# A change to a kernel

A Trainium2 kernel in raw Bass. Each change is traced through the code before it is run; then its result is given, and at the end why.

## The inputs

From the reference program:

~~~python
kernel_name = 'mk_dlrm_tower_d1_rec_r8_456d15'
~~~

The reference program's inputs, by name, type and shape:

~~~text
dense_ctx: float32 [2048, 16]
ids: int32 [2048, 39]
tbl_0: float32 [1000, 16]
tbl_1: float32 [1000, 16]
tbl_2: float32 [12500, 16]
tbl_3: float32 [1000, 16]
tbl_4: float32 [12500, 16]
tbl_5: float32 [1250, 16]
tbl_6: float32 [1000, 16]
tbl_7: float32 [12500, 16]
tbl_8: float32 [1000, 16]
tbl_9: float32 [125000, 16]
tbl_10: float32 [125000, 16]
tbl_11: float32 [12500, 16]
tbl_12: float32 [12500, 16]
tbl_13: float32 [125000, 16]
tbl_14: float32 [125000, 16]
tbl_15: float32 [125000, 16]
tbl_16: float32 [1250, 16]
tbl_17: float32 [1000, 16]
tbl_18: float32 [12500, 16]
tbl_19: float32 [12500, 16]
tbl_20: float32 [1000, 16]
tbl_21: float32 [1250, 16]
tbl_22: float32 [125000, 16]
tbl_23: float32 [1250, 16]
tbl_24: float32 [1250, 16]
tbl_25: float32 [12500, 16]
tbl_26: float32 [1000, 16]
tbl_27: float32 [125000, 16]
tbl_28: float32 [125000, 16]
tbl_29: float32 [1000, 16]
tbl_30: float32 [125000, 16]
tbl_31: float32 [125000, 16]
tbl_32: float32 [1250, 16]
tbl_33: float32 [1250, 16]
tbl_34: float32 [1000, 16]
tbl_35: float32 [125000, 16]
tbl_36: float32 [1000, 16]
tbl_37: float32 [125000, 16]
tbl_38: float32 [1000, 16]
W_top1: float32 [208, 512]
b_top1: float32 [512]
W_top2: float32 [512, 256]
b_top2: float32 [256]
W_top3: float32 [256, 1]
L0_rec_W0: float32 [128, 1521]
L0_rec_b0: float32 [128]
L0_rec_W1: float32 [128, 2496]
L0_rec_b1: float32 [128]
~~~

## The kernel

This version passes the check below. Parts that the changes do not touch are left out, as marked.

~~~python
from collections import namedtuple
from contextlib import ExitStack
import concourse.bass as bass
import numpy as np
from concourse import mybir
F32 = mybir.dt.float32
F32R = mybir.dt.float32r
I32 = mybir.dt.int32
ALU = mybir.AluOpType
ACT = mybir.ActivationFunctionType
AX_X = mybir.AxisListType.X
P = 128
B, F, D = 2048, 39, 16
H1, OUT = 64, 128
TILES = B // P
HALVES = 2
DH = D // HALVES
COLS = P * DH
BANK = 512
NBANK = COLS // BANK
GROUPS = 3
P0 = GROUPS * F
SHIFT_BASE_STEP = [(0, 1), (3, 1), (6, 1), (0, 0), (17, 0)]
NX = len(SHIFT_BASE_STEP)
X_ORDER = (3, 0, 1, 2, 4)
LEFT = (NX, NX)
LEFT_PARTS = [(h, q) for h in range(HALVES) for q in range(NBANK)]
LEFT_ROWS = P // len(LEFT_PARTS)
LEFT_BASE, LEFT_APART = 18, 4
SPARE, SPARE_STEP = 10, 2
SPARE_FROM = {0: 19, 1: 20, 2: 21, 3: 0, 4: 1}
ROWS0 = P0 + SPARE
LANDED = 16 * 2
LEFT_LANDED = 16 * 2 * len(LEFT_PARTS)
XROWS = max([b + s * (GROUPS - 1) + F for b, s in SHIFT_BASE_STEP] + [LEFT_ROWS - 2 + LEFT_BASE + LEFT_APART + 1]
            + [f + SPARE_STEP * (SPARE - 1) + 1 for f in SPARE_FROM.values()])
XD = F * D
PIECES = -(-XD // P)
LAST_PIECE = XD - (PIECES - 1) * P
AGAIN = -(-(XROWS - F) * D // P)
assert 0 < AGAIN < PIECES
X_WRITES = 3
HOT_ROWS = 125
HOT = ((1000, 4), (1000, 4), (1000, 4), (1250, 4), (1250, 3))
SIDE = 4
HOT_CHUNKS = [v // HOT_ROWS for v, _ in HOT]
HOT_SIDES = [sides for _, sides in HOT]
HOT_FIELDS = sum(HOT_SIDES)
HOT_AT = [sum(HOT_SIDES[:m]) for m in range(len(HOT))]
HOT_TABLE_AT = [sum(c * n * D for c, n in zip(HOT_CHUNKS[:m], HOT_SIDES)) for m in range(len(HOT))]
HOT_TABLES = sum(c * n * D for c, n in zip(HOT_CHUNKS, HOT_SIDES))
HOT_COUNTS = sorted(set(HOT_CHUNKS))
HOT_COUNT_AT = {c: sum(HOT_COUNTS[:n]) for n, c in enumerate(HOT_COUNTS)}
HOT_TABLE_PARTS = (slice(0, HOT_TABLE_AT[3]), slice(HOT_TABLE_AT[3], HOT_TABLES))
HOT_BATCHES = ((0, 3), (3, 5))
POOLED = F - HOT_FIELDS
FIRST_PIECES = -(-POOLED * D // P)
FIRST_LAST = POOLED * D - (FIRST_PIECES - 1) * P
POOLED_AGAIN = min(XROWS - F, POOLED) * D
HOT_AGAIN = max(0, -(-(XROWS - F - POOLED) // SIDE))
assert all(v == HOT_ROWS * c for (v, _), c in zip(HOT, HOT_CHUNKS)) and HOT_AGAIN <= HOT_BATCHES[0][1]
def field_order(sizes):
    hot = []
    for v, sides in HOT:
        hot += [f for f in range(F) if sizes[f] == v and f not in hot][:sides]
    return [f for f in range(F) if f not in hot] + hot
RY, RX, UY, VX = 4, 5, 16, 8
# ... lines 68 to 71 left out
MOST = 3
S_FREE = ((1, 0, 2), NBANK * 4), ((4, 3), NBANK * 8)
def steps_of(units, split_at):
    return [(units[n - 1] if n - 1 in split_at else None, unit)
            for n, unit in enumerate(units) if n not in split_at]
STEPS0 = [steps_of(units, SPLIT_AT0) for units in UNITS0]
STEPS1 = steps_of(UNITS1, SPLIT_AT1)
def parts(unit):
    return (tuple(range(NBANK)),) if len(unit) * NBANK <= MOST else tuple((q,) for q in range(NBANK))
def granules(steps):
    return [(unit, banks, split) for first, second in steps for unit, split in ((first, True), (second, False))
            if unit is not None for banks in parts(unit)]
REDUCE_AT = 1
FIRST_HOOK = 0
AHEAD = NBANK
NUNIT = 6
SPLIT_BANKS = 9
SPLIT_AT = (0, 3, 6, 0, 3, 5, 7, 3)
WT1_USED, FEAT_USED = 4, 1
HID1, HID2 = 512, 256
M1, M2 = HID1 // P, HID2 // P
QB = B // BANK
TILES_PER_Q = TILES // QB
EMBS, IDS = 2, 3
SMALL = {"hot_counts": sum(HOT_COUNTS), "b0": 1, "b1": 1, "bt1": M1, "bt2": M2, "wt3": M2}
SMALL_AT = {name: sum(list(SMALL.values())[:n]) for n, name in enumerate(SMALL)}
Count = namedtuple("Count", "units plains splits")
def size(steps):
    formed = granules(steps)
    splits = sum(split for _, _, split in formed)
    return Count(len(formed), len(formed) - splits, splits)
def kinds(steps):
    return [split for _, _, split in granules(steps)]
def plus(*counts):
    return Count(*(sum(column) for column in zip(*counts)))
def split_granules(steps):
    return [(n + 1, unit) for n, (unit, _, split) in enumerate(granules(steps)) if split]
def shares_banks(order):
    unit = [unit for _, unit in split_granules(STEPS1)]
    held = [set(range(at, at + len(one))) for at, one in zip(SPLIT_AT, unit)]
    return max((n for n in range(order) if held[n] & held[order]), default=None)
C0, C1 = size(STEPS0[0]), size(STEPS1)
assert size(STEPS0[1]) == C0
PROLOGUE = Count(0, 0, 0)
L0_ODD = C0
L1_EVEN = plus(C0, C0)
L0_EVEN = L1_LAST = plus(C0, C0, C1)
L1_ODD = plus(C0, C0, C1, C0)
FIRST_L1, FIRST_L0_ODD = C0, plus(C0, C1)
PER_TILE = plus(C0, C0, C1, C1)
assert PER_TILE.units % NUNIT == 0 and C0.splits == 0 and C1.splits == len(SPLIT_AT)
ALL = plus(*[PER_TILE] * TILES)
def before(i, turn):
    return Count(*(i * per + at for per, at in zip(PER_TILE, turn)))
def products_of(steps, split):
    return sorted(pair for step in steps for pair in (step[0] if split else step[1]) or ())
PLAIN0 = products_of(STEPS0[0], False)
PLAIN1, SPLIT1 = products_of(STEPS1, False), products_of(STEPS1, True)
def interaction_kernel(nc, *, dense_t, ids, hot_ids, hot_tables, small, tables, w0_plain, w1_plain, w1_split,
                       wt1, wt2, ident, out):
    with ExitStack() as ctx:
        def sb(name, shape, dt=F32):
            return ctx.enter_context(nc.sbuf_tensor(name, shape, dt))
        def ps(name, shape):
            return ctx.enter_context(nc.psum_tensor(name, shape, F32))
        def sem(name):
            return ctx.enter_context(nc.semaphore(name))
        x_dram = nc.dram_tensor("x_rows", [TILES, XD + AGAIN * P, P], F32, kind="ExternalOutput").ap()
        ident_sb = sb("ident_sb", [P, P])
        ids_ring = sb("ids_ring", [P, IDS, F], I32)
        emb = [sb(f"emb{n}", [P, XD]) for n in range(EMBS)]
        x_stage = sb("x_stage", [P, PIECES, P])
        head_tiles = sb("x_tiles", [P, NX, COLS])
        x_tiles = head_tiles[0:P0]
        x_rows0 = head_tiles[0:ROWS0]
        left_tiles = sb("left_tiles", [P, 2, BANK])
        s_tiles = sb("s_tiles", [P, RX, COLS])
        t_tiles = sb("t_tiles", [P, HALVES, RY, COLS])
        unit_ring = sb("unit_ring", [P, NUNIT, MOST, BANK])
        high_ring = sb("high_ring", [P, SPLIT_BANKS, BANK], F32R)
        low_ring = sb("low_ring", [P, SPLIT_BANKS, BANK], F32R)
        hidden = sb("hidden", [H1, COLS])
        direct0 = sb("direct0", [P, COLS])
        direct1 = sb("direct1", [P, HALVES, COLS])
        w0_sb = sb("w0_sb", [P, len(PLAIN0), OUT])
        w1_sb = sb("w1_sb", [P, len(PLAIN1), OUT])
        w1_high = sb("w1_high", [P, len(SPLIT1), OUT], F32R)
        w1_low = sb("w1_low", [P, len(SPLIT1), OUT], F32R)
        small_sb = sb("small_sb", [P, sum(SMALL.values())])
# ... lines 161 to 173 left out
        ones_sb = t_tiles[0:1, 1].rearrange("p j c -> p (j c)")[:, HOT_FIELDS * P:HOT_FIELDS * P + HOT_ROWS]
        s_room, x_room = (tiles[0:HOT_ROWS].rearrange("p k c -> p (k c)") for tiles in (s_tiles, head_tiles))
        unit_room = units_flat[0:HOT_ROWS, 4 * BANK:]
        one_hot = [part[:, 0:n * c * P].rearrange("p (g c b) -> p g c b", g=n, b=P)
# ... lines 178 to 233 left out
        second_x = [sem(f"second_x{j}") for j in range(NX)]
        s_loaded = [sem(f"s_loaded{k}") for k in range(RX)]
        t_loaded = [[sem(f"t_loaded{h}_{j}") for j in range(RY)] for h in range(HALVES)]
        units_formed = sem("units_formed")
        highs_formed = sem("highs_formed")
        lows_formed = sem("lows_formed")
        plains_used = sem("plains_used")
# ... lines 241 to 265 left out
        CONSTS_LANDED = 16 * len(consts)
        HOT_WRITTEN = 16 * (len(HOT_BATCHES) * SIDE + (SIDE if HOT_AGAIN > 0 else 0) + 1)
        block = ctx.enter_context(nc.Block())
        def x_view(i, h, j):
            base, step = SHIFT_BASE_STEP[j]
            rows = x_dram[i]
            return bass.AP(rows.tensor, rows.offset + base * (D * P) + h * COLS,
                           [[D * P, F], [step * D * P, GROUPS], [1, COLS]])
        def spare_view(i, h, j):
            rows = x_dram[i]
            return bass.AP(rows.tensor, rows.offset + SPARE_FROM[j] * (D * P) + h * COLS,
                           [[SPARE_STEP * D * P, SPARE], [1, COLS]])
        def left_view(i, h, side, q):
            rows = x_dram[i]
            at = rows.offset + h * COLS + q * BANK
            if side == 0:
                return bass.AP(rows.tensor, at, [[D * P, LEFT_ROWS], [1, BANK]])
            return bass.AP(rows.tensor, at + LEFT_BASE * (D * P),
                           [[2 * D * P, LEFT_ROWS // 2], [LEFT_APART * D * P, 2], [1, BANK]])
        def left_rows(n):
            return slice(n * LEFT_ROWS, (n + 1) * LEFT_ROWS)
        def s_view(i, h, k):
            rows = x_dram[i]
            return bass.AP(rows.tensor, rows.offset + k * (D * P) + h * COLS,
                           [[0, UY], [RX * D * P, VX], [1, COLS]])
        def t_view(j):
            return hidden[j:H1:RY, :].unsqueeze(1).broadcast_to([UY, VX, COLS])
        @block.sync
        def _(sp):
# ... lines 295 to 301 left out
            def write_x(i):
                def to(line, count, lines=P):
                    return x_dram[i, line:line + (count - 1) * P + lines].rearrange("(t p) b -> p t b", p=lines)
                whole, again = to(0, PIECES - 1), to(XD, AGAIN)
                last = to((PIECES - 1) * P, 1, LAST_PIECE)
                sp.wait_ge(x_staged, i + 1)
                sp.dma_start(whole, x_stage[:, 0:PIECES - 1, :]).then_inc(x_written, 16)
                sp.dma_start(last, x_stage[0:LAST_PIECE, PIECES - 1:PIECES, :]).then_inc(x_written, 16)
                sp.dma_start(again, x_stage[:, 0:AGAIN, :]).then_inc(x_written, 16)
            def load_x(i, h, last_use):
                written = i * (16 * X_WRITES) + 16 * X_WRITES
                views = [x_view(i, h, j) for j in range(NX)]
                spares = [spare_view(i, h, j) for j in range(NX)]
                lefts = [(n, side, left_view(i, part, side, q)) for n, (part, q) in enumerate(LEFT_PARTS)
                         for side in range(2)] if h == 0 else []
                sp.wait_ge(units_formed, last_use)
                sp.wait_ge(x_written, written)
                for j in X_ORDER:
                    sp.dma_start(x_tiles[:, j, :], views[j]).then_inc(x_loaded[j], 16)
                    sp.dma_start(head_tiles[P0:ROWS0, j, :], spares[j]).then_inc(x_loaded[j], 16)
                for n, side, view in lefts:
                    sp.dma_start(left_tiles[left_rows(n), side, :], view).then_inc(left_loaded, 16)
            def write_first_x():
                def to(line, count, lines=P):
                    return x_dram[0, line:line + (count - 1) * P + lines].rearrange("(t p) b -> p t b", p=lines)
                whole = FIRST_PIECES - 1
                sp.wait_ge(x_staged, 1)
                sp.dma_start(to(0, whole), x_stage[:, 0:whole, :]).then_inc(x_written, 16)
                sp.dma_start(to(whole * P, 1, FIRST_LAST), x_stage[0:FIRST_LAST, whole:whole + 1, :])\
                    .then_inc(x_written, 16)
                sp.wait_ge(x_written, 16 * X_WRITES)
                sp.wait_ge(hot_written, HOT_WRITTEN)
            def load_first_x():
                for j in X_ORDER:
                    sp.dma_start(x_tiles[:, j, :], x_view(0, 0, j)).then_inc(x_loaded[j], 16)
            def load_second_x():
                for j in X_ORDER:
                    tile = spare_right if j == NX - 1 else spare_head[:, j, :]
                    sp.dma_start(tile[0:P0, :], x_view(0, 1, j)).then_inc(second_x[j], 16)
                    sp.dma_start(tile[P0:ROWS0, :], spare_view(0, 1, j)).then_inc(second_x[j], 16)
            def load_s(i, h, done=None, turn=None):
                views = [s_view(i, h, k) for k in range(RX)]
                for ks, formed in S_FREE:
                    if turn is not None:
                        sp.wait_ge(units_formed, before(done, turn).units + formed)
                    for k in ks:
                        sp.dma_start(s_tiles[:, k, :], views[k]).then_inc(s_loaded[k], 16)
            def load_second_s(ks, formed):
                sp.wait_ge(units_formed, FIRST_L1.units + formed)
                for k in ks:
                    sp.dma_start(s_tiles[:, k, :], s_view(0, 1, k)).then_inc(s_loaded[k], 16)
            def load_t(i, h):
                sp.wait_ge(hidden_ready, 2 * i + h + 1)
                for j in range(RY):
                    sp.dma_start(t_tiles[:, h, j, :], t_view(j)).then_inc(t_loaded[h][j], 16)
            write_first_x()
            load_first_x()
            sp.wait_ge(x_loaded[X_ORDER[3]], LANDED)
            load_s(0, 0)
            load_t(0, 0)
            sp.wait_ge(feat_zeroed, 1)
            load_second_x()
            sp.dma_start(feat_b[0:D, :], dense_t).then_inc(dense_in, 16)
            write_x(1)
            load_x(1, 0, FIRST_L1.units)
            load_second_s(*S_FREE[0])
            load_t(0, 1)
            load_second_s(*S_FREE[1])
            load_x(1, 1, L1_ODD.units)
            load_t(1, 0)
            load_s(1, 0, 0, L1_ODD)
            write_x(2)
            def tile(i):
                load_x(i + 1, 0, before(i, L1_EVEN).units)
                load_t(i, 1)
                load_s(i, 1, i, L1_EVEN)
                load_x(i + 1, 1, before(i, L1_ODD).units)
                load_t(i + 1, 0)
                load_s(i + 1, 0, i, L1_ODD)
            tile(1)
            with sp.Fori(2, TILES - 1) as i:
                write_x(i + 1)
                tile(i)
            i = TILES - 1
            load_t(i, 1)
            load_s(i, 1, i, L1_EVEN)
            sp.wait_ge(units_formed, before(TILES - 1, L1_EVEN).units)
            sp.dma_start(wt1_sb, wt1).then_inc(head_weights_in, 16)
            sp.dma_start(wt2_sb, wt2).then_inc(head_weights_in, 16)
            sp.wait_ge(y_ready, 1)
            sp.dma_start(out.rearrange("(q b) o -> q (b o)", q=QB), y_sb).then_inc(y_out, 16)
            sp.wait_ge(y_out, 16)
        @block.gpsimd
        def _(pool):
            def gather(i):
                pool.sem_inc(gather_begun, 1)
                for f in range(F if i > 0 else POOLED):
                    nc.gpsimd.indirect_dma_start(
                        out=emb[i % EMBS][:, f * D:(f + 1) * D], out_offset=None, in_=tables[f],
                        in_offset=bass.IndirectOffsetOnAxis(ap=ids_ring[:, i % IDS, f:f + 1], axis=0),
                    ).then_inc(gathered[i % EMBS], 16)
            pool.wait_ge(first_ids_in, 16)
            for i in range(TILES):
                if i >= EMBS:
                    pool.wait_ge(x_transposed, i - EMBS + 1)
                if i > 0:
                    pool.wait_ge(ids_in, i * 16)
# ... lines 409 to 412 left out
        def _(pe):
            def transpose_x(rows):
                pe.sem_inc(transpose_begun, 1)
                for t in range(PIECES):
                    lines = P if t < PIECES - 1 else LAST_PIECE
                    last = nc.tensor.transpose(ps_x[0:lines, t * P:(t + 1) * P], rows[:, t * P:t * P + lines],
                                               ident_sb[:])
                last.then_inc(x_transposed, 1)
            def transpose_first(rows):
                pe.sem_inc(transpose_begun, 1)
                pe.wait_ge(hot_formed, HOT_AT[2])
                for t in range(FIRST_PIECES):
                    lines = P if t < FIRST_PIECES - 1 else FIRST_LAST
                    last = nc.tensor.transpose(ps_x[0:lines, t * P:(t + 1) * P], rows[:, t * P:t * P + lines],
                                               ident_sb[:])
                last.then_inc(x_transposed, 1)
            def spread_ids():
                pe.wait_ge(ones_ready, 1)
                for m, sides in enumerate(HOT_SIDES):
                    if m in (0, 2):
                        pe.wait_ge(hot_row_ready, m // 2 + 1)
                    nc.tensor.matmul(hot_numbers[m], ones_sb, hot_row[:, HOT_AT[m] * P:(HOT_AT[m] + sides) * P],
                                     start=True, stop=True).then_inc(hot_spread, 1)
            def take_hot():
                for m, (chunks, sides) in enumerate(zip(HOT_CHUNKS, HOT_SIDES)):
# ... lines 438 to 449 left out
                    mm.then_inc(hot_taken, 1)
            def keep_busy(count):
                for _ in range(count):
                    nc.tensor.matmul(ps_1[:, 0:BANK], ident_sb[:], w1_sb[:, 0:BANK // OUT, :], start=True, stop=True)
            def left_part(slot):
                weights = w0_sb[:, PLAIN0.index(LEFT), :]
                for n, (h, q) in enumerate(LEFT_PARTS):
                    rows = left_rows(n)
                    mm = nc.tensor.matmul(ps_0[h][:, q * BANK:(q + 1) * BANK], weights[rows], unit_ring[rows, slot, 0, :],
                                          start=(h == 1), stop=(h == 0))
                mm.then_inc(plains_used, 1)
            def plain(acc, granule, weights, order, slot, rows, first, last):
                unit, banks, _ = granule
                if unit == [LEFT]:
                    left_part(slot)
                    return
                for n, pair in enumerate(unit):
                    for at, q in enumerate(banks):
                        mm = nc.tensor.matmul(acc[:, q * BANK:(q + 1) * BANK], weights[0:rows, order.index(pair), :],
                                              unit_ring[0:rows, slot, n * len(banks) + at, :],
                                              start=(first and n == 0), stop=(last and n == len(unit) - 1))
                mm.then_inc(plains_used, 1)
            def split(acc, granule, high, low, order, at, last):
                unit, (q,), _ = granule
                for n, pair in enumerate(unit):
                    passes = ((high, high_ring), (low, high_ring), (high, low_ring))
                    for m, (weights, ring) in enumerate(passes):
                        mm = nc.tensor.matmul(acc[:, q * BANK:(q + 1) * BANK], weights[:, order.index(pair), :],
                                              ring[:, at + n, :], start=False,
                                              stop=(last and n == len(unit) - 1 and m == 2))
                mm.then_inc(splits_used, 1)
            def layer(acc, steps, rows, weights, orders, done, turn, split_first=False, hook=None, hook_at=0, begun_before=False):
                whole, high, low = weights
                splits = formed = 0
                for step, (split_unit, plain_unit) in enumerate(steps):
                    end = step == len(steps) - 1
# ... lines 486 to 489 left out
                    def plain_part(n, last):
                        pe.wait_ge(units_formed, done.units + (formed + n + 1))
                        plain(acc, part[n], whole, orders[0], (turn.units + formed + n) % NUNIT, rows,
                              step == 0 and not begun_before, last)
                    def split_part(n, last):
                        pe.wait_ge(lows_formed, done.splits + (begun + n + 1))
                        split(acc, part[n], high, low, orders[1], SPLIT_AT[begun + n], last)
                    if not of_split:
                        for n in of_plain:
                            plain_part(n, end)
                    elif end and split_first:
                        for n in of_split:
                            split_part(n, False)
                        for n in of_plain:
                            plain_part(n, True)
                    else:
                        for n, m in zip(of_plain, of_split):
                            plain_part(n, False)
                            split_part(m, end)
                    formed += len(part)
                    splits += len(of_split)
                    if step == hook_at and hook is not None:
                        hook()
            def layer0(i, turn, h, evacuated=None):
                def right_half_free():
                    if evacuated is not None:
                        pe.wait_ge(l0_evacuated, evacuated)
                layer(ps_0[h], STEPS0[h], ROWS0, (w0_sb, None, None), (PLAIN0, None), before(i, turn), turn,
                      hook=right_half_free if h == 0 else None, hook_at=len(STEPS0[h]) - 2, begun_before=(h == 1))
            def layer1(i, turn, split_first=False, hook=None, hook_at=0):
                layer(ps_1, STEPS1, P, (w1_sb, w1_high, w1_low), (PLAIN1, SPLIT1), before(i, turn), turn,
                      split_first, hook, hook_at)
            spread_ids()
            take_hot()
            pe.wait_ge(consts_in, CONSTS_LANDED)
            pe.wait_ge(gathered[0], 16 * POOLED)
            transpose_first(emb[0])
            pe.wait_ge(weights_summed, 1)
            pe.wait_ge(weights_split, 1)
            def as_x_arrives():
                for j in X_ORDER[:3]:
                    pe.wait_ge(x_loaded[j], LANDED)
                    keep_busy(2)
            as_x_arrives()
            layer0(0, PROLOGUE, 0)
            keep_busy(4)
            pe.wait_ge(t_loaded[0][0], 16)
            keep_busy(3)
            def layer0_odd(i, turn=L0_ODD):
                layer0(i, turn, 1)
            def layer1_even(i, turn=L1_EVEN, hook=None, hook_at=0):
                pe.wait_ge(l1_evacuated, i * HALVES + 1)
                layer1(i, turn, hook=hook, hook_at=hook_at)
            def layer0_even(i):
                pe.wait_ge(l0_evacuated, i * HALVES + 1)
                layer0(i, L0_EVEN, 0, i * HALVES + 2)
            def layer1_odd(i, turn=L1_ODD, split_first=False, hook=None, hook_at=0):
                pe.wait_ge(l1_evacuated, i * HALVES + 2)
                layer1(i, turn, split_first, hook, hook_at)
            def next_x(i, n, count):
                pe.wait_ge(x_staged, i)
                pe.wait_ge(gathered[n], count)
                transpose_x(emb[n])
            layer1_even(0, FIRST_L1, hook=lambda: next_x(1, 1, 16 * F), hook_at=FIRST_HOOK)
            layer0_odd(0, FIRST_L0_ODD)
            layer0_even(0)
            layer1_odd(0)
            next_x(2, 0, 16 * (POOLED + F))
            layer0_odd(1)
            layer1_even(1)
            layer0_even(1)
            layer1_odd(1)
            next_x(3, 1, 2 * 16 * F)
            layer0_odd(2)
            layer1_even(2)
            layer0_even(2)
            layer1_odd(2)
            with pe.Fori(0, (TILES - 1 - 3) // EMBS) as turn:
                for n in range(EMBS):
                    i = turn * EMBS + (n + 3)
                    next_x(i + 1, n, turn * (16 * F) + 16 * (2 * F + (POOLED if n == 0 else F)))
                    layer0_odd(i)
                    layer1_even(i)
                    layer0_even(i)
                    layer1_odd(i)
            i = TILES - 1
            layer0_odd(i)
            layer1_even(i)
            layer1_odd(i, L1_LAST, split_first=True)
            def three_passes(out, high, low, moving_high, moving_low, first, last):
                nc.tensor.matmul(out, high, moving_high, start=first, stop=False)
                nc.tensor.matmul(out, low, moving_high, start=False, stop=False)
                return nc.tensor.matmul(out, high, moving_low, start=False, stop=last)
            def head1(q):
                pe.wait_ge(feat_lows_formed, 2 * (q + 1))
                for m in range(M1):
                    if q > 0:
                        pe.wait_ge(h1_ready, M1 * (q - 1) + m + 1)
                    part = slice(m * P, (m + 1) * P)
                    for kt in range(2):
                        mm = three_passes(head_banks[m], wt1_high[:, kt, part], wt1_low[:, kt, part],
                                          feat_high[:, kt, :], feat_low[:, kt, :], kt == 0, kt == 1)
                    mm.then_inc(h1_summed, 1)
            def head2(q):
                if q > 0:
                    pe.wait_ge(h2_ready, M2 * q)
                for kt in range(M1):
                    pe.wait_ge(h1_lows_formed, M1 * q + kt + 1)
                    for m in range(M2):
                        part = slice(m * P, (m + 1) * P)
                        mm = three_passes(head_banks[M1 + m], wt2_high[:, kt, part], wt2_low[:, kt, part],
                                          h1_high[:, kt, :], h1_low[:, kt, :], kt == 0, kt == M1 - 1)
                    mm.then_inc(h1_used, 1)
            def head3():
                for kt in range(M2):
                    for q in range(QB):
                        pe.wait_ge(h2_ready, M2 * q + kt + 1)
                        at = q * (P // QB)
                        mm = nc.tensor.matmul(head_banks[M1 + M2][at:at + 1, :], wt3_sb[:, kt:kt + 1],
                                              h2_sb[:, q, kt, :], start=(kt == 0), stop=(kt == M2 - 1))
                        if kt == M2 - 1:
                            mm.then_inc(y_summed, 1)
# ... lines 612 to 623 left out
        def _(act):
            def stage_x(i):
                act.wait_ge(x_transposed, i + 1)
                whole = (PIECES - 1) * P
                nc.scalar.activation(x_stage[:, 0:PIECES - 1, :].rearrange("p t b -> p (t b)"), ps_x[:, 0:whole],
                                     ACT.Copy)
                nc.scalar.activation(x_stage[0:LAST_PIECE, PIECES - 1, :], ps_x[0:LAST_PIECE, whole:whole + P],
                                     ACT.Copy).then_inc(x_staged, 1)
            def prepare_hot():
                act.wait_ge(hot_ids_in, 16)
                middle = HOT_AT[2] * P
                for part in (slice(0, middle), slice(middle, HOT_FIELDS * P)):
                    nc.scalar.activation(hot_row[:, part], hot_ids_sb[:, part], ACT.Copy).then_inc(hot_row_ready, 1)
            def write_hot(batch):
                begin, end = HOT_BATCHES[batch]
                act.wait_ge(hot_staged, batch + 1)
                def lines(line, count):
                    rows = x_dram[0]
                    return bass.AP(rows.tensor, rows.offset + line * P, [[P, D], [SIDE * D * P, count], [1, P]])
# ... lines 643 to 650 left out
            def stage_hot(batch):
                begin, end = HOT_BATCHES[batch]
                act.wait_ge(hot_taken, end)
                for g in range(SIDE):
                    rows = slice(g * 32, g * 32 + D)
                    count = sum(sides > g for sides in HOT_SIDES[begin:end])
                    last = nc.scalar.activation(hot_stage[rows, begin * P:(begin + count) * P],
                                                hot_ps[batch][rows, 0:count * P], ACT.Copy)
                last.then_inc(hot_staged, 1)
            def stage_first():
                whole = (FIRST_PIECES - 1) * P
                act.wait_ge(x_transposed, 1)
                nc.scalar.activation(x_stage[:, 0:FIRST_PIECES - 1, :].rearrange("p t b -> p (t b)"),
                                     ps_x[:, 0:whole], ACT.Copy)
                nc.scalar.activation(x_stage[0:FIRST_LAST, FIRST_PIECES - 1, :], ps_x[0:FIRST_LAST, whole:whole + P],
                                     ACT.Copy).then_inc(x_staged, 1)
            def write_first_again():
                def to(line, count, lines=P):
                    return x_dram[0, line:line + (count - 1) * P + lines].rearrange("(t p) b -> p t b", p=lines)
                whole = POOLED_AGAIN // P
                rest = POOLED_AGAIN - whole * P
                act.wait_ge(x_staged, 1)
                act.dma_start(to(XD, whole), x_stage[:, 0:whole, :]).then_inc(x_written, 16)
                act.dma_start(to(XD + whole * P, 1, rest), x_stage[0:rest, whole:whole + 1, :]).then_inc(hot_written, 16)
                act.wait_ge(x_written, 16 * X_WRITES)
                act.wait_ge(hot_written, HOT_WRITTEN)
            def load_first_x():
                for j in X_ORDER:
                    act.dma_start(head_tiles[P0:ROWS0, j, :], spare_view(0, 0, j)).then_inc(x_loaded[j], 16)
                act.wait_ge(x_loaded[X_ORDER[2]], LANDED)
                for n, (h, q) in enumerate(LEFT_PARTS):
                    for side in range(2):
                        act.dma_start(left_tiles[left_rows(n), side, :], left_view(0, h, side, q))\
                            .then_inc(left_loaded, 16)
            def highs1(i, turn, which):
                done = before(i, turn)
                for order, (formed, unit) in list(enumerate(split_granules(STEPS1)))[which]:
                    shared = shares_banks(order)
                    free = done.splits if shared is None else done.splits + (shared + 1)
                    at = slice(SPLIT_AT[order], SPLIT_AT[order] + len(unit))
                    act.wait_ge(units_formed, done.units + formed)
                    if not isinstance(free, int) or free > 0:
                        act.wait_ge(splits_used, free)
                    nc.scalar.activation(high_ring[:, at, :],
                                         unit_ring[:, (turn.units + formed - 1) % NUNIT, 0:len(unit), :],
                                         ACT.Copy).then_inc(highs_formed, 1)
            def move_sums0(i):
                act.wait_ge(sums0, i + 1)
                nc.scalar.activation(feat_b[H1:P, bass.ds(i * P, P)], direct0_sums[0:H1, :],
                                     ACT.Copy).then_inc(sums0_moved, 1)
            def evacuate0(i, turn, tile, h):
                for j in range(RY):
                    if h == 1:
                        act.wait_ge(t_loaded[0][j], (tile + 1) * 16)
                    elif not (isinstance(tile, int) and tile == 0):
                        act.wait_ge(t_loaded[1][j], tile * 16)
                act.wait_ge(plains_used, before(i, turn).plains + C0.plains)
                nc.scalar.activation(hidden[0:H1, :], ps_0[h][0:H1, :], ACT.Relu, bias=b0_sb[0:H1]).then_inc(hidden_ready, 1)
                if h == 0 and not (isinstance(tile, int) and tile == 0):
                    act.wait_ge(sums0, tile)
                nc.scalar.activation(direct0[h * H1:(h + 1) * H1, :].rearrange("p (b d) -> p d b", d=DH), ps_0[h][H1:P, :].rearrange("p (d b) -> p d b", d=DH),
                                     ACT.Relu, bias=b0_sb[H1:P]).then_inc(l0_evacuated, 1)
            def evacuate1(i, turn, h):
                if turn == L1_LAST:
                    act.wait_ge(plains_used, before(i, turn).plains + C1.plains)
                else:
                    act.wait_ge(splits_used, before(i, turn).splits + C1.splits)
                if h == 0 and not (isinstance(i, int) and i == 0):
                    act.wait_ge(sums1, i)
                nc.scalar.activation(direct1[:].rearrange("p h c -> p (h c)").rearrange("p (b d) -> p d b", d=D)[:, h * DH:(h + 1) * DH, :], ps_1[:].rearrange("p (d b) -> p d b", d=DH),
                                     ACT.Relu, bias=b1_sb).then_inc(l1_evacuated, 1)
            act.sem_inc(l1_evacuated, 1)
            prepare_hot()
            stage_hot(0)
            write_hot(0)
            act.wait_ge(consts_in, CONSTS_LANDED)
            nc.scalar.activation(w1_high[:], w1_split_in, ACT.Copy).then_inc(weights_high, 1)
            stage_hot(1)
            write_hot(1)
            stage_first()
            write_first_again()
            load_first_x()
            evacuate0(0, PROLOGUE, 0, 0)
            def next_x(i):
                act.wait_ge(x_written, i * (16 * X_WRITES))
                stage_x(i)
            def tile(i):
                next_x(i + 1)
                highs1(i, L1_EVEN, slice(0, AHEAD))
                evacuate0(i, L0_ODD, i, 1)
                highs1(i, L1_EVEN, slice(AHEAD, None))
                move_sums0(i)
                evacuate1(i, L1_EVEN, 0)
                highs1(i, L1_ODD, slice(0, AHEAD))
                evacuate0(i, L0_EVEN, i + 1, 0)
                highs1(i, L1_ODD, slice(AHEAD, None))
                evacuate1(i, L1_ODD, 1)
            staged_at = AHEAD * (FIRST_HOOK + 2)
            highs1(0, FIRST_L1, slice(0, staged_at))
            stage_x(1)
            highs1(0, FIRST_L1, slice(staged_at, None))
            evacuate1(0, FIRST_L1, 0)
            evacuate0(0, FIRST_L0_ODD, 0, 1)
            highs1(0, L1_ODD, slice(0, AHEAD))
            evacuate0(0, L0_EVEN, 1, 0)
            move_sums0(0)
            highs1(0, L1_ODD, slice(AHEAD, None))
            evacuate1(0, L1_ODD, 1)
            tile(1)
            with act.Fori(2, TILES - 1) as i:
                tile(i)
            i = TILES - 1
            highs1(i, L1_EVEN, slice(0, AHEAD))
            evacuate0(i, L0_ODD, i, 1)
            highs1(i, L1_EVEN, slice(AHEAD, None))
            move_sums0(i)
            evacuate1(i, L1_EVEN, 0)
            highs1(i, L1_LAST, slice(None))
            def feat_highs(q):
                act.wait_ge(sums0_joined, TILES_PER_Q * (q + 1))
                act.wait_ge(sums1, TILES_PER_Q * (q + 1))
                if q == 0:
                    act.wait_ge(splits_used, ALL.splits - FEAT_USED)
                else:
                    act.wait_ge(h1_summed, M1 * q)
                for kt, feat in enumerate((feat_a, feat_b)):
                    nc.scalar.activation(feat_high[:, kt, :], feat[:, q * BANK:(q + 1) * BANK],
                                         ACT.Copy).then_inc(feat_highs_formed, 1)
            def take1(q):
                for m in range(M1):
                    act.wait_ge(h1_summed, M1 * q + m + 1)
                    if q > 0:
                        act.wait_ge(h1_lows_formed, M1 * (q - 1) + m + 1)
                    nc.scalar.activation(h1_sb[:, m, :], head_banks[m], ACT.Relu,
                                         bias=bt1_sb[:, m:m + 1]).then_inc(h1_ready, 1)
                    act.wait_ge(h1_ready, M1 * q + m + 1)
                    if q > 0:
                        act.wait_ge(h1_used, M1 * (q - 1) + m + 1)
                    nc.scalar.activation(h1_high[:, m, :], h1_sb[:, m, :], ACT.Copy).then_inc(h1_highs_formed, 1)
            def take2(q):
                act.wait_ge(h1_used, M1 * (q + 1))
                for m in range(M2):
                    nc.scalar.activation(h2_sb[:, q, m, :], head_banks[M1 + m], ACT.Relu,
                                         bias=bt2_sb[:, m:m + 1]).then_inc(h2_ready, 1)
            act.wait_ge(splits_used, ALL.splits - WT1_USED)
            act.wait_ge(head_weights_in, 32)
# ... lines 797 to 800 left out
            nc.scalar.activation(wt2_high, wt2_sb, ACT.Copy).then_inc(wt2_high_ready, 1)
            evacuate1(i, L1_LAST, 1)
            for q in range(QB):
                take1(q)
# ... lines 805 to 808 left out
        def _(dve):
            def form_left(slot):
                nc.vector.tensor_tensor(unit_ring[:, slot, 0, :], left_tiles[:, 0, :], left_tiles[:, 1, :],
                                        ALU.mult).then_inc(units_formed, 1)
            def form(out, granule, left, right):
                unit, banks, _ = granule
                cols = slice(banks[0] * BANK, (banks[-1] + 1) * BANK)
                def operand(tiles, indices):
                    if set(indices) == {NX - 1} and tiles is spare:
                        if len(indices) == 1:
                            return spare_right[0:ROWS0, cols].rearrange("p (q c) -> p q c", c=BANK)
                        return spare_right[0:ROWS0, cols].unsqueeze(1).broadcast_to([ROWS0, len(indices), BANK])
                    if len(indices) == 1:
                        return tiles[:, indices[0], cols].rearrange("p (q c) -> p q c", c=BANK)
                    if len(set(indices)) == 1:
                        one = tiles[:, indices[0], cols].unsqueeze(1)
                        return one.broadcast_to([one.shape[0], len(indices), BANK])
                    return tiles[:, indices[0]:indices[-1] + 1, cols]
                nc.vector.tensor_tensor(out[:, 0:len(unit) * len(banks), :], operand(left, [a for a, _ in unit]),
                                        operand(right, [b for _, b in unit]), ALU.mult).then_inc(units_formed, 1)
            def layer(steps, rows, left, right, done, turn, previous, arrived, between=(), reduce_at=REDUCE_AT):
                recent = kinds(previous)
                plains = splits = formed = lows = 0
                def slot_free():
                    last = recent[-NUNIT:]
                    if len(last) < NUNIT:
                        return
                    if last[0]:
                        dve.wait_ge(lows_formed, done.splits + (splits - sum(last[1:])))
                    else:
                        dve.wait_ge(plains_used, done.plains + (plains - (NUNIT - 1 - sum(last[1:]))))
                for step, (split_unit, plain_unit) in enumerate(steps):
                    whole = []
                    for granule in granules([(split_unit, plain_unit)]):
                        unit, _, is_split = granule
                        arrived(unit)
                        slot_free()
                        slot = unit_ring[0:rows, (turn.units + formed) % NUNIT]
                        if unit == [LEFT]:
                            form_left((turn.units + formed) % NUNIT)
                        else:
                            form(slot, granule, left, right)
                        formed += 1
                        recent.append(is_split)
                        if is_split:
# ... lines 854 to 857 left out
                        if whole:
                            at = slice(SPLIT_AT[lows], SPLIT_AT[lows] + len(split_unit))
                            dve.wait_ge(highs_formed, done.splits + (lows + 1))
                            nc.vector.tensor_tensor(low_ring[0:rows, at, :], whole.pop(0),
                                                    high_ring[0:rows, at, :].bitcast(F32),
                                                    ALU.subtract).then_inc(lows_formed, 1)
                            lows += 1
                    if step >= reduce_at and step - reduce_at < len(between):
                        for work in between[step - reduce_at]:
                            work()
            def layer0(i, turn, tile, h, previous=STEPS1):
                waited = set()
                first = isinstance(tile, int) and tile == 0
                second = first and h == 1
                nth = 1 if first else tile * HALVES + h
                def arrived(unit):
                    if unit == [LEFT]:
                        dve.wait_ge(left_loaded, (tile + 1) * LEFT_LANDED)
                        return
                    for j in sorted({j for pair in unit for j in pair} - waited):
                        if second:
                            dve.wait_ge(second_x[j], LANDED)
                        else:
                            dve.wait_ge(x_loaded[j], nth * LANDED)
                        waited.add(j)
                tiles = spare if second else x_rows0
                layer(STEPS0[h], ROWS0, tiles, tiles, before(i, turn), turn, previous, arrived)
            def layer1(i, turn, h, between=(), previous=None, reduce_at=REDUCE_AT):
                waited = set()
                if previous is None:
                    previous = STEPS1 + STEPS0[1 - h]
                def arrived(unit):
                    for k, j in unit:
                        if ("s", k) not in waited:
                            dve.wait_ge(s_loaded[k], (i * HALVES + h + 1) * 16)
                        if ("t", j) not in waited:
                            dve.wait_ge(t_loaded[h][j], (i + 1) * 16)
                        waited.update((("s", k), ("t", j)))
                layer(STEPS1, P, s_tiles, t_tiles[:, h], before(i, turn), turn, previous,
                      arrived, between, reduce_at)
            def sum0(i):
                dve.wait_ge(l0_evacuated, i * HALVES + 2)
                if not (isinstance(i, int) and i == 0):
                    dve.wait_ge(sums0_joined, i)
                nc.vector.tensor_reduce(direct0_sums[:],
                                        direct0[:].rearrange("p (b d) -> p b d", d=DH), AX_X,
                                        ALU.add).then_inc(sums0, 1)
            def sum1(i):
                dve.wait_ge(l1_evacuated, i * HALVES + 3)
                nc.vector.tensor_reduce(feat_a[:, bass.ds(i * P, P)],
                                        direct1[:].rearrange("p h c -> p (h c)").rearrange("p (b d) -> p b d", d=D),
                                        AX_X, ALU.add).then_inc(sums1, 1)
            def sums_of(before_last, last):
                return (((lambda: sum1(before_last),) if before_last is not None else ()),
                        (lambda: sum0(last),))
            def join_sums0(i):
                dve.wait_ge(sums0_moved, i + 1)
                own = feat_b[H1:P, bass.ds(i * P, P)]
                nc.vector.tensor_tensor(own, own, direct0_sums[H1:P, :], ALU.add).then_inc(sums0_joined, 1)
            def joins_of(i):
                return ((lambda: join_sums0(i),),)
            spare = spare_head[0:ROWS0]
            nc.vector.memset(ones_sb, 1.0).then_inc(ones_ready, 1)
            dve.wait_ge(small_in, 16)
            for m, (chunks, sides) in enumerate(zip(HOT_CHUNKS, HOT_SIDES)):
                counts = hot_counts_sb[:, HOT_COUNT_AT[chunks]:HOT_COUNT_AT[chunks] + chunks]
                dve.wait_ge(hot_spread, m + 1)
                if m >= 3:
                    dve.wait_ge(hot_taken, m - 2)
                for g in range(sides):
                    number = hot_numbers[m][:, g * P:(g + 1) * P].unsqueeze(1)
                    nc.vector.tensor_tensor(one_hot[m][:, g, :, :], number.broadcast_to([HOT_ROWS, chunks, P]),
                                            counts.unsqueeze(2).broadcast_to([HOT_ROWS, chunks, P]),
                                            ALU.is_equal).then_inc(hot_formed, 1)
            dve.wait_ge(consts_in, CONSTS_LANDED)
            nc.vector.tensor_tensor(w0_sb[:], w0_plain_in[:, 0], w0_plain_in[:, 1], ALU.add).then_inc(weights_summed, 1)
            dve.wait_ge(weights_high, 1)
            nc.vector.tensor_tensor(w1_low[:], w1_split_in, w1_high[:].bitcast(F32), ALU.subtract)\
                .then_inc(weights_split, 1)
            nc.vector.memset(feat_b[0:H1, :], 0.0).then_inc(feat_zeroed, 1)
            dve.wait_ge(weights_summed, 1)
            dve.wait_ge(weights_split, 1)
            layer0(0, PROLOGUE, 0, 0, previous=())
            layer1(0, FIRST_L1, 0, previous=STEPS0[0])
            layer0(0, FIRST_L0_ODD, 0, 1)
            layer0(0, L0_EVEN, 1, 0, previous=STEPS1 + STEPS0[1])
            layer1(0, L1_ODD, 1, ((lambda: sum0(0),), (), (lambda: join_sums0(0),)), STEPS0[1] + STEPS0[0], reduce_at=0)
            with dve.Fori(1, TILES - 1) as i:
                layer0(i, L0_ODD, i, 1)
                layer1(i, L1_EVEN, 0, sums_of(i - 1, i))
                layer0(i, L0_EVEN, i + 1, 0)
                layer1(i, L1_ODD, 1, joins_of(i))
            i = TILES - 1
            layer0(i, L0_ODD, i, 1)
            layer1(i, L1_EVEN, 0, sums_of(i - 1, i))
            layer1(i, L1_LAST, 1, joins_of(i), previous=STEPS1)
            def feat_lows(q):
                for kt, feat in enumerate((feat_a, feat_b)):
                    dve.wait_ge(feat_highs_formed, 2 * q + kt + 1)
                    nc.vector.tensor_tensor(feat_low[:, kt, :], feat[:, q * BANK:(q + 1) * BANK],
                                            feat_high[:, kt, :].bitcast(F32),
                                            ALU.subtract).then_inc(feat_lows_formed, 1)
            def h1_lows(q):
                for m in range(M1):
                    dve.wait_ge(h1_highs_formed, M1 * q + m + 1)
                    nc.vector.tensor_tensor(h1_low[:, m, :], h1_sb[:, m, :], h1_high[:, m, :].bitcast(F32),
                                            ALU.subtract).then_inc(h1_lows_formed, 1)
            def take_y():
                dve.wait_ge(y_summed, QB)
                nc.vector.tensor_copy(y_rows, head_banks[M1 + M2]).then_inc(y_ready, 1)
            dve.wait_ge(wt1_high_ready, 1)
            nc.vector.tensor_tensor(wt1_low, wt1_sb, wt1_high.bitcast(F32), ALU.subtract).then_inc(wt1_split, 1)
            feat_lows(0)
            sum1(i)
            dve.wait_ge(wt2_high_ready, 1)
            nc.vector.tensor_tensor(wt2_low, wt2_sb, wt2_high.bitcast(F32), ALU.subtract).then_inc(wt2_split, 1)
            for q in range(QB):
                h1_lows(q)
                if q + 1 < QB:
                    feat_lows(q + 1)
            take_y()
def shifts(j, r):
    base, step = SHIFT_BASE_STEP[j]
    return [(r + base + step * g) % F for g in range(GROUPS)]
def layer0_rows():
    places = []
    for n, (a, b) in enumerate(PLAIN0):
# ... lines 985 to 1006 left out
def layer1_rows():
    pairs = PLAIN1 + SPLIT1
    place = np.full((P, len(pairs)), -1)
    for p in range(P):
        u, v = divmod(p, VX)
        for n, (k, j) in enumerate(pairs):
            if RX * v + k < F:
                place[p, n] = (RY * u + j) * F + RX * v + k
    return place
def rows_or_zero(w, place):
    laid = np.zeros(place.shape + (w.shape[0],), w.dtype)
    laid[place >= 0] = w.T[place[place >= 0]]
    return laid
def lines_of(rows):
    return np.concatenate([rows, np.zeros((P - rows.shape[0], rows.shape[1]), rows.dtype)], axis=0)
def kernel(**inputs):
# ... lines 1023 to 1056 left out
    aps = {name: nc.dram_tensor(name, x.shape, mybir.dt.from_np(x.dtype), kind="ExternalInput").ap()
           for name, x in arrays.items()}
    out = nc.dram_tensor("out_y", (B, 1), F32, kind="ExternalOutput").ap()
# ... lines 1060 to 1065 left out
~~~

## The check

Each version is built for the chip and then run in the instruction-level simulator with its race detector on. The run must end, and the outputs must be finite and agree with the reference within bounds. A version can fail by a data race, a semaphore race, a deadlock, NaN or inf, wrong values, a read of memory that it has not written, or a refusal by the build. The simulator fills memory that was never written with NaN and refuses most reads of bytes that still belong to an earlier tile.

## Change 1, to the kernel above

~~~diff
--- before.py
+++ after.py
@@ -117,7 +117,6 @@
 L1_EVEN = plus(C0, C0)
 L0_EVEN = L1_LAST = plus(C0, C0, C1)
 L1_ODD = plus(C0, C0, C1, C0)
-FIRST_L1, FIRST_L0_ODD = C0, plus(C0, C1)
 PER_TILE = plus(C0, C0, C1, C1)
 assert PER_TILE.units % NUNIT == 0 and C0.splits == 0 and C1.splits == len(SPLIT_AT)
 ALL = plus(*[PER_TILE] * TILES)
@@ -347,7 +346,7 @@
                     for k in ks:
                         sp.dma_start(s_tiles[:, k, :], views[k]).then_inc(s_loaded[k], 16)
             def load_second_s(ks, formed):
-                sp.wait_ge(units_formed, FIRST_L1.units + formed)
+                sp.wait_ge(units_formed, L1_EVEN.units + formed)
                 for k in ks:
                     sp.dma_start(s_tiles[:, k, :], s_view(0, 1, k)).then_inc(s_loaded[k], 16)
             def load_t(i, h):
@@ -357,15 +356,18 @@
             write_first_x()
             load_first_x()
             sp.wait_ge(x_loaded[X_ORDER[3]], LANDED)
-            load_s(0, 0)
+            load_second_x()
+            for k in S_FREE[0][0]:
+                sp.dma_start(s_tiles[:, k, :], s_view(0, 0, k)).then_inc(s_loaded[k], 16)
             load_t(0, 0)
+            for k in S_FREE[1][0]:
+                sp.dma_start(s_tiles[:, k, :], s_view(0, 0, k)).then_inc(s_loaded[k], 16)
+            load_t(0, 1)
             sp.wait_ge(feat_zeroed, 1)
-            load_second_x()
             sp.dma_start(feat_b[0:D, :], dense_t).then_inc(dense_in, 16)
             write_x(1)
-            load_x(1, 0, FIRST_L1.units)
+            load_x(1, 0, C0.units)
             load_second_s(*S_FREE[0])
-            load_t(0, 1)
             load_second_s(*S_FREE[1])
             load_x(1, 1, L1_ODD.units)
             load_t(1, 0)
@@ -532,9 +534,6 @@
                     keep_busy(2)
             as_x_arrives()
             layer0(0, PROLOGUE, 0)
-            keep_busy(4)
-            pe.wait_ge(t_loaded[0][0], 16)
-            keep_busy(3)
             def layer0_odd(i, turn=L0_ODD):
                 layer0(i, turn, 1)
             def layer1_even(i, turn=L1_EVEN, hook=None, hook_at=0):
@@ -550,8 +549,8 @@
                 pe.wait_ge(x_staged, i)
                 pe.wait_ge(gathered[n], count)
                 transpose_x(emb[n])
-            layer1_even(0, FIRST_L1, hook=lambda: next_x(1, 1, 16 * F), hook_at=FIRST_HOOK)
-            layer0_odd(0, FIRST_L0_ODD)
+            layer0_odd(0)
+            layer1_even(0, hook=lambda: next_x(1, 1, 16 * F), hook_at=FIRST_HOOK)
             layer0_even(0)
             layer1_odd(0)
             next_x(2, 0, 16 * (POOLED + F))
@@ -746,14 +745,15 @@
                 highs1(i, L1_ODD, slice(AHEAD, None))
                 evacuate1(i, L1_ODD, 1)
             staged_at = AHEAD * (FIRST_HOOK + 2)
-            highs1(0, FIRST_L1, slice(0, staged_at))
+            highs1(0, L1_EVEN, slice(0, AHEAD))
+            evacuate0(0, L0_ODD, 0, 1)
+            highs1(0, L1_EVEN, slice(AHEAD, staged_at))
             stage_x(1)
-            highs1(0, FIRST_L1, slice(staged_at, None))
-            evacuate1(0, FIRST_L1, 0)
-            evacuate0(0, FIRST_L0_ODD, 0, 1)
+            highs1(0, L1_EVEN, slice(staged_at, None))
+            move_sums0(0)
+            evacuate1(0, L1_EVEN, 0)
             highs1(0, L1_ODD, slice(0, AHEAD))
             evacuate0(0, L0_EVEN, 1, 0)
-            move_sums0(0)
             highs1(0, L1_ODD, slice(AHEAD, None))
             evacuate1(0, L1_ODD, 1)
             tile(1)
@@ -938,10 +938,10 @@
             dve.wait_ge(weights_summed, 1)
             dve.wait_ge(weights_split, 1)
             layer0(0, PROLOGUE, 0, 0, previous=())
-            layer1(0, FIRST_L1, 0, previous=STEPS0[0])
-            layer0(0, FIRST_L0_ODD, 0, 1)
+            layer0(0, L0_ODD, 0, 1, previous=STEPS0[0])
+            layer1(0, L1_EVEN, 0, sums_of(None, 0), previous=STEPS0[0] + STEPS0[1])
             layer0(0, L0_EVEN, 1, 0, previous=STEPS1 + STEPS0[1])
-            layer1(0, L1_ODD, 1, ((lambda: sum0(0),), (), (lambda: join_sums0(0),)), STEPS0[1] + STEPS0[0], reduce_at=0)
+            layer1(0, L1_ODD, 1, joins_of(0), previous=STEPS1 + STEPS0[0])
             with dve.Fori(1, TILES - 1) as i:
                 layer0(i, L0_ODD, i, 1)
                 layer1(i, L1_EVEN, 0, sums_of(i - 1, i))
~~~

### Trace

1. Hunks in diff order.
- `FIRST_L1`, `FIRST_L0_ODD` deleted.
- `load_second_s` waits on `units_formed` at `L1_EVEN.units + formed` (`s_tiles`).
- SP prologue: `load_second_x` (`spare_head`, `spare_right`) moves ahead of the s loads and `feat_zeroed`. The s loads are split around `load_t(0, 0)`, `load_t(0, 1)` comes earlier, and `load_x(1, 0, ...)` waits for `C0.units`.
- PE: seven `keep_busy` matmuls and one `t_loaded` wait go; `layer0_odd(0)` precedes `layer1_even(0)`.
- ACT: `evacuate0(0, L0_ODD, 0, 1)` falls between highs, and `move_sums0(0)` moves earlier.
- DVE: layer0 half 1 precedes layer1 half 0. `sum0(0)` and `join_sums0(0)` follow the steady pattern. The line `layer0(0, L0_EVEN, 1, 0, previous=STEPS1 + STEPS0[1])` is unchanged.

2. Removed names. Every use of `FIRST_L1` and `FIRST_L0_ODD` in printed lines is replaced. The turns now run PROLOGUE, `L0_ODD = C0`, `L1_EVEN = 2*C0`, `L0_EVEN = 2*C0 + C1`, `L1_ODD`, as in the loop. Slot numbering agrees on PE, ACT and DVE.

3. Does the SP order deadlock? `load_t(0, 1)` needs `hidden_ready` 2, which is ACT's `evacuate0(0, L0_ODD, 0, 1)`. ACT first runs `highs1(0, L1_EVEN, slice(0, 2))`, which needs layer1 granules from DVE. Those need `s_loaded` 16 and `t_loaded[0]` 16, and all these loads are issued before `load_t(0, 1)`. PE needs units, `lows_formed` and `l1_evacuated` 1, the last given by `act.sem_inc`. The transpose hook needs `x_staged` 1. `stage_x(1)` needs the hook at step 0, and `highs1` orders 2 and 3 wait for `units_formed` and, in order 3, an earlier split. `sum0(0)` needs `l0_evacuated` 2, and that evacuation precedes the later highs. No cycle appears.

4. Are `x_tiles` and `s_tiles` overwritten early? `load_x(1, 0, C0.units)` waits until all of layer0 half 0 is formed, and half 1 reads `spare`, not `head_tiles`. `load_second_s` waits for `2*C0.units` plus 8 or 16 formed granules, matching the new position. Both close.

5. Is `load_second_x` early enough to hit live constants? The old position followed `load_t(0, 0)` and `feat_zeroed`, so it came after DVE read `w0_plain_in` and `w1_split_in`. The new position follows only `x_loaded[2]` at 32, reached through ACT, PE transposes and the hot path, none of which waits for `weights_summed`. Whether `spare_head` or `spare_right` overlays those inputs is in lines left out, so this stays undecided. `load_t(0, 1)` after the spare reads is covered, since `hidden_ready` 2 follows `plains_used` at `2*C0.plains`.

6. Slot history on DVE. `layer` begins with `recent = kinds(previous)`, and `slot_free` decides from the last six kinds which consumer must be done.
- `layer0(0, L0_ODD, ..., previous=STEPS0[0])`: true history.
- `layer1(0, L1_EVEN, ..., previous=STEPS0[0] + STEPS0[1])`: true history.
- `layer1(0, L1_ODD, ..., previous=STEPS1 + STEPS0[0])`: true history.
- `layer0(0, L0_EVEN, 1, 0, previous=STEPS1 + STEPS0[1])`: the real predecessor is now `layer1`, so the history is STEPS1 alone. The loop's same call uses the default `previous=STEPS1`.

7. Sizes. `UNITS0` and `UNITS1` are left out, but the printed constants confine them. `C0.splits == 0`, and `C1.splits == 8`. The `zip(of_plain, of_split)` on PE pairs two plain granules with two split ones in a split step, and `granules` lists the splits first. `split_first` in the last layer shows that the final step has a split. `L1_LAST` evacuation on `plains_used` agrees. Taking four such steps, C1 is 16 units, 8 of them plain, ending P,P,S,S,P,P. `(2*C0 + 2*C1) % 6 == 0` then allows `C0.units` of 5.

8. Numbers at `L0_EVEN`. `done.plains = 5 + 5 + 8 = 18`. The recorded last six are one P from STEPS1 and five P from STEPS0[1], so the sum of splits is 0.
- First granule: waits `plains_used >= 18 - 5 = 13`. The slot's real occupant, six back, is plain number 15.
- Second granule: waits 14. The real occupant is plain number 16.
With the true history the waits would be 15 and 16. The stale list counts the two splits as plains and weakens the wait by two.

9. Does some other wait close it? Before leaving layer1, DVE waits `highs_formed` for split order 7. ACT's high for that order waits `splits_used` for the sharing order 4 (`SPLIT_AT` 3 and 3), count 5. PE runs plain 11, split 1, ... plain 15, split 5, so that chain does cover plain 15. The Trainium skill's TensorE page says matmuls complete in program order, so the count is sound. Plain 16 lies after split 5 and is not covered.

10. Remaining waits for the second granule. `x_loaded` at 64 depends on `x_written`, `x_staged` 2 and the step 0 transpose, hence plain 12. `sum0(0)` depends on plains 10. Slot waits inside layer1 reach plain 14. Nothing brings `plains_used` to 16, so DVE's `tensor_tensor` into that `unit_ring` slot is unordered with the PE matmul reading it as plain 16's moving operand. The architecture page of the Trainium skill says engines run in parallel and synchronise only through semaphores.

11. A longer `C0`, or an extra unsplit step at the start of STEPS1, leaves the tail and the fault in place: the recorded kinds still hold fewer splits than the real tail.

12. Weighing. Step 5 is possible but rests on hidden aliases. Steps 6 to 10 give a missing order on `unit_ring` that holds on every schedule, and a race detector would be expected to report it before any value is compared. The forecast is a data race between DVE forming layer0 of tile 1 and PE still reading layer1's late plain granules.

Verdict before the run: it fails with a data race (chance of passing: 14 in 100).

### Result

The version failed with a data race.

~~~text
RaceCondition: Single-core race (core 0)
WRITE(unit_ring) without proper synchronization with prior op READ(unit_ring) which is PE instruction #270, but this WRITE is only synchronized with PE instructions through #269.
Prior Instruction I-2648 :  PE Matmult wait:S[units_formed]>=22 out=[dt.float32@ps_1_set+512:[[1024, 128], [1, 512]]] in=[dt.float32@unit_ring_set+4608:[[9216, 128], [1, 512]], dt.float32@w1_sb_set+768:[[1280, 128], [1, 128]]] start_tensor_calc=False stop_tensor_calc=False tile_size=(128, 128) tile_position=(0, 0) 
Current Instruction I-5104 : DVE TensorTensor wait:S[plains_used]>=14 out=[dt.float32@unit_ring_set+4608:[[9216, 127], [1, 1536]]] in=[dt.float32@x_tiles_set+512:[[5120, 127], [1024, 3], [1, 512]], dt.float32@x_tiles_set+3584:[[5120, 127], [0, 3], [1, 512]]] op=AluOpType.mult  update:S[units_formed]++1
~~~

## Trying a fix

Steps 6 to 10 found it. The message's `units_formed` 22 is step 8's plain 16, in slot 3 of `unit_ring`, and DVE's `plains_used` 14 is the stale wait. The repair must supply the true history, `STEPS1`, in DVE's first `L0_EVEN` call, as the loop does.

~~~diff
--- before.py
+++ after.py
@@ -941,5 +941,5 @@
             layer0(0, L0_ODD, 0, 1, previous=STEPS0[0])
             layer1(0, L1_EVEN, 0, sums_of(None, 0), previous=STEPS0[0] + STEPS0[1])
-            layer0(0, L0_EVEN, 1, 0, previous=STEPS1 + STEPS0[1])
+            layer0(0, L0_EVEN, 1, 0)
             layer1(0, L1_ODD, 1, joins_of(0), previous=STEPS1 + STEPS0[0])
             with dve.Fori(1, TILES - 1) as i:
~~~

With the default history the two waits become `plains_used` 15 and 16, so DVE overwrites slot 3 only after PE has read it. PE reaches both counts without needing the new units, so no deadlock should follow. The other `previous` arguments match their new places. The remaining risk is a hidden alias under the earlier `load_second_x`, but the run already passed that point without a report. Chance of passing: 87 in 100.

The patched version passed the check.

The pass confirms that the race on `unit_ring` is gone and that no second fault stood behind it in the simulator; the patched version was not run on a chip. The patch cures the fault: the first slot waits now follow the true order of the units. It gives up no part of the change. The counts 15 and 16 rest on step 7's guess at left-out unit lists. No other printed `previous` argument needs mending.

## Why change 1 failed

A slot of `unit_ring` may be rewritten only after its last reader, ordered by a wait for that reader's count or by another chain of waits. `slot_free` chooses its wait from the history given in `previous`. The rule comes from the code and from the Trainium skill's architecture page: engines synchronise only through semaphores. Before the change layer0 half 1 really came just before this call, so `STEPS1 + STEPS0[1]` was true. A chip could overwrite a moving operand still being read (not run).

The trace in hindsight. The forecast was right, and steps 6 to 10 decided it. Step 7 inferred the unit layout from left-out `UNITS0` and `UNITS1`. Step 9's sharing order 4 also rested on unprinted split lengths: an overlap with order 5 would have raised the wait to six splits and covered plain 16, and the report of #269 as the last ordered instruction speaks against it. Step 5's doubt about the early `load_second_x` is settled for the simulator only, since the patched version keeps that order and passed.

To carry over. When phases that share a slot ring are reordered, compare every hand-written history argument with the phases that now really precede the call, as far back as the ring's slots reach, and recompute the reuse waits for the first slots from it.
